# A change to a kernel

A Trainium2 kernel in raw Bass. Each change is traced through the code before it is run; then its result is given, and at the end why.

## The inputs

From the reference program:

~~~python
kernel_name = 'mk_decoder_postln_d2_seqx_r4_00c96a'
~~~

The reference program's inputs, by name, type and shape:

~~~text
x: float32 [16, 256, 256]
ctx_1024: float32 [16, 256, 256]
itok_BxSx64_0_2047: int32 [16, 256, 64]
L0_attn_W_in: float32 [256, 1024]
L0_attn_conv_w: float32 [512, 4]
L0_attn_conv_b: float32 [512]
L0_attn_W_xproj: float32 [512, 96]
L0_attn_W_dt: float32 [64, 512]
L0_attn_b_dt: float32 [512]
L0_attn_A_log: float32 [512, 16]
L0_attn_Dp: float32 [512]
L0_attn_W_out: float32 [512, 256]
L0_xattn_W_q: float32 [256, 256]
L0_xattn_W_kv_down: float32 [128, 256]
L0_xattn_W_kv_up: float32 [512, 128]
L0_xattn_W_out: float32 [256, 256]
L0_ffn_ln1_g: float32 [256]
L0_ffn_ln1_b: float32 [256]
L0_ffn_w1: float32 [1024, 256]
L0_ffn_b1: float32 [1024]
L0_ffn_ln2_g: float32 [1024]
L0_ffn_ln2_b: float32 [1024]
L0_ffn_w2: float32 [256, 1024]
L0_ffn_b2: float32 [256]
L1_attn_head_mask: float32 [16]
L1_attn_qkv_w: float32 [768, 256]
L1_attn_qkv_b: float32 [768]
L1_attn_fc_w: float32 [256, 256]
L1_attn_fc_b: float32 [256]
L1_xattn_Wq: float32 [256, 1024]
L1_xattn_Wkv: float32 [256, 2048]
L1_xattn_Wo: float32 [1024, 256]
L1_xattn_bo: float32 [256]
L1_ffn_router_w: float32 [256, 8]
L1_ffn_w_gate: float32 [8, 256, 128]
L1_ffn_w_up: float32 [8, 256, 128]
L1_ffn_w_down: float32 [8, 128, 256]
L1_ffn_ws_gate: float32 [256, 256]
L1_ffn_ws_up: float32 [256, 256]
L1_ffn_ws_down: float32 [256, 256]
~~~

## The kernel

This version passes the check below. Parts that the changes do not touch are left out, as marked.

~~~python
from contextlib import ExitStack
import numpy as np
import concourse.bass as bass
from concourse import mybir
F32 = mybir.dt.float32
BF16 = mybir.dt.bfloat16
I32 = mybir.dt.int32
ALU = mybir.AluOpType
ACT = mybir.ActivationFunctionType
AX = mybir.AxisListType.X
P = 128
B, T, D = 16, 256, 256
TT = T // P
KD = D // P
DI, NS, TAPS, RANK = 512, 16, 4, 64
M = DI // P
# ... lines 17 to 22 left out
FF = 1024
KF = FF // P
# ... lines 25 to 44 left out
def at(i, per, n):
    return i * per + n
def merged(first, second, order):
    ahead, turns = order
    pieces = {"x": first, "y": second}
    next(first), next(second)
    for _ in range(ahead):
        next(first)
# ... lines 53 to 59 left out
        self.eng, self.sem, self.i, self.per, self.n = eng, sem, i, per, 0
# ... lines 61 to 66 left out
        self.did(ins)
        self.settle()
    def close(self):
        assert self.n == self.per, f"steps per sequence: {self.n}, stated {self.per}"
X_STEPS = 55
END_STEPS = 5
DIGIT_STEPS = 8
DT_STEPS = 6
Y_STEPS = 38
A_STEPS = 5
AY_STEPS = 3
# ... lines 78 to 85 stand in the diff
    ("wq0", (P, KD, 512), F32), ("wdown0", (P, KD, P), F32), ("wk0", (P, 512), F32),
    ("wv0", (P, D), F32), ("wo0", (P, KD, D), F32),
    ("ln1g", (P, D), F32), ("ln1b", (P, D), F32), ("fb2", (P, D), F32),
    ("wq1", (P, KD, 512), F32), ("wk1", (P, KD, 512), F32), ("wv1", (P, KD, D), F32),
    ("vb1", (P, D), F32), ("wo1", (P, KD, D), F32), ("ob1", (P, D), F32),
    ("ob2", (P, D), F32), ("selx", (P, 8, P), BF16), ("tri", (P, E, E), F32),
    ("router", (P, KD, E), F32),
]
FIRST = 21
def build(nc, dram, out):
    ctx = ExitStack()
    with ctx:
        def sb(name, shape, dt=F32):
            return ctx.enter_context(nc.sbuf_tensor(name, list(shape), dt))
        def sem(name):
            return ctx.enter_context(nc.semaphore(name))
        W = {name: sb(name, shape, dt) for name, shape, dt in RESIDENT}
        w1q = sb("w1q", (P, KD, FF), BF16)
        w2q = sb("w2q", (P, KF, D), BF16)
        wide = sb("wide", (P, 6144))
        down = sb("down", (P, KM * D))
        wq2, wk2, wv2 = (wide[:, 2048 * n:2048 * n + 2048].rearrange("p (k f) -> p k f", k=KD) for n in range(3))
        wgate, wup = (wide[:, 2560 * n:2560 * n + 2560].rearrange("p (k f) -> p k f", k=KD) for n in range(2))
        wo2 = down[:, 0:8 * D].rearrange("p (k d) -> p k d", d=D)
        wmoe = down[:].rearrange("p (k d) -> p k d", d=D)
        wscale = sb("wscale", (P, 8))
        epsc = sb("epsc", (P, 1))
        onec = sb("onec", (P, 1))
        aneg = sb("aneg", (P, UNITS, 2))
        xh = sb("xh", (P, 2, TT, D))
        xTx = sb("xTx", (P, KD, T))
        xTy = sb("xTy", (P, KD, T))
        ctxT = sb("ctxT", (P, 2, KD, T))
# ... lines 119 to 125 stand in the diff
        shiftT = sb("shiftT", (P, T), BF16)
        rmax = sb("rmax", (P, TT, 2, 8))
# ... lines 128 to 135 stand in the diff
        kbp, hmp, augp = sb("kbp", (P, 2, 4)), sb("hmp", (P, 2, 4)), sb("augp", (P, 2, 4))
        qbh = sb("qbh", (P, 4))
        hmq = sb("hmq", (P, 4))
        EARLY = 11792
        RX, RY = EARLY + 5632, 9216
        region_x = sb("region_x", (P, RX))
        region_y = sb("region_y", (P, RY))
        def carve(region, size, start, shape, dt=F32):
            n = int(np.prod(shape))
            words = n if dt != BF16 else n // 2
            assert start + words <= size, (start, shape)
# ... lines 147 to 158 left out
        xc, zs, conv = in_x(EARLY, (M, T)), in_x(EARLY + 1024, (M, T)), in_x(EARLY + 2048, (M, T))
        taps = [in_x(EARLY + 3072 + 512 * k, (2, T)) for k in range(TAPS - 1)]
        yT, csb = in_x(2048, (M, T)), in_x(EARLY + 5120, (2, T))
        bsb = in_x(1536, (2, T))
        dtr = in_x(4096, (T,))
        sp_x, sp_e, sp_l = conv, in_x(EARLY + 3072, (M, T)), in_x(EARLY + 4096, (M, T))
        sp_u = in_x(0, (M, T))
# ... lines 166 to 173 left out
        fh, qb, qT, hn = in_x(0, (TT, FF)), in_x(2048, (TT, FF), BF16), in_x(3072, (KF, T), BF16), in_x(4096, (TT, D))
# ... lines 175 to 182 left out
        scratch = nc.dram_tensor("rows_of_dt", (2, 2, P, M * T), F32)
        ps = ctx.enter_context(nc.psum_tensor("ps", [P, 8, 512], F32))
        def bank(n, a=None):
            ap = ps[:, n, :]
            return ap.rearrange("p (a b) -> p a b", a=a or 2)
# ... lines 188 to 199 left out
        cnt_ps, cnt_sb, cntT, cnt_max, cntk_ps, cntk_sb = (
            sem("cnt_ps"), sem("cnt_sb"), sem("cntT"), sem("cnt_max"), sem("cntk_ps"), sem("cntk_sb"))
# ... lines 202 to 208 left out
        class Stream:
            def __init__(self, tag, sums, versions, norms):
                self.sums, self.versions, self.norms = sums, versions, norms
                self.sum_ps, self.sum_read = sem(tag + "_sum_ps"), sem(tag + "_sum_read")
                self.x_ready, self.xT_ps, self.xT_ready = sem(tag + "_x_ready"), sem(tag + "_xT_ps"), sem(tag + "_xT_ready")
                self.var_ready, self.rstd_guess = sem(tag + "_var_ready"), sem(tag + "_rstd_guess")
                self.stats, self.mv = sb(tag + "_stats", (P, TT, 2, 6)), sb(tag + "_mv", (P, TT, 2))
                self.lnv, self.rstd, self.nt = sb(tag + "_lnv", (P, TT)), sb(tag + "_rstd", (P, TT)), sb(tag + "_nt", (P, TT))
        X, Y = Stream("x", 3, 3, 5), Stream("y", 3, 2, 3)
        f_q, f_qT_ps, f_qT, f_h_ps, f_h, f_gelu = (
            sem("f_q"), sem("f_qT_ps"), sem("f_qT"), sem("f_h_ps"), sem("f_h"), sem("f_gelu"))
        r_ps, r_max, r_exp, r_w, wT_ps, wT_sb = (
# ... lines 221 to 227 stand in the diff
                self.base, self.masked, self.first_pair = base, masked, first_pair
                self.VP, self.NM = VP, NM
                if place:
                    self.QT, self.KT = place(0, (4, T)), (place(1024, (4, T)), place(other_keys, (4, T)))
                    self.PT, self.junk = place(2048, (8, TT, T)), place(2048, (8, T))
                    self.OTu = self.QT
                    self.On, self.OT = place(6144, (TT, D)), place(6656, (KD, T))
                    self.ckvT = place(7168, (T,))
                    self.rinv = sb(tag + "_rinv", (P, TT, 4, 4))
                    self.oT_ps, self.norm = sem(tag + "_oT_ps"), sem(tag + "_norm")
                    self.on_ps, self.oT = sem(tag + "_on_ps"), sem(tag + "_oT")
# ... lines 239 to 264 left out
        def _(sp):
            def store_rows(i, what, src, half):
                rows = scratch[i % 2, what][:, 512 * half:512 * half + 512]
                return sp.dma_start(rows, src[:, 2 * half:2 * half + 2].rearrange("p m t -> p (m t)"))
            def spread_rows(i, what, k, dst):
                m, e, j = k // 8, k // 4 % 2, k % 4
                first = 32 * j + 16 * e
                rows = scratch[i % 2, what][first:first + 16, T * m:T * m + T]
                return sp.dma_start(dst, rows.unsqueeze(1).to_broadcast([16, 8, T]))
# ... lines 274 to 287 left out
            def first_half(i):
# ... lines 289 to 297 left out
                for k in range(UNITS):
# ... lines 299 to 304 left out
                    if k >= SLOTS:
                        sp.wait_ge(decay_ready, at(i, UNITS, k - SLOTS + 1))
                    spread_rows(i, 0, k, dt_rep[k % SLOTS]).then_inc(rep_dt[k % SLOTS], 16)
                    yield
                    if k == 4:
                        sp.wait_ge(cnt_ps, at(i, 4, 4))
                    if k >= SLOTS and k % 4 == 3:
                        sp.wait_ge(dbx_pool, at(i, UNITS // 4, (k - SLOTS) // 4 + 1))
                    elif k >= SLOTS:
                        sp.wait_ge(dbx, at(i, 24, (k - SLOTS) // 4 * 3 + k % 4 + 1))
                    if k == 0 or k == UNITS // 2:
                        sp.wait_ge(dt_stored[1], at(i, 32, 16 if k == 0 else 32))
# ... lines 317 to 322 stand in the diff
                            load_x(i)
                yield
                sp.wait_ge(decay_ready, at(i, UNITS, UNITS))
                sp.wait_ge(dbx, at(i, 24, 24))
                sp.wait_ge(dbx_pool, at(i, UNITS // 4, UNITS // 4))
                for row, name in ((fb1, "fb1"), (ln2g, "ln2g"), (ln2b, "ln2b")):
                    sp.dma_start(row, dram[name]).then_inc(rows_loaded, 16)
                yield
                if i + 1 < B:
                    sp.wait_ge(digit_step, at(i, DIGIT_STEPS, DIGIT_STEPS))
                    load_choices(i + 1)
                    sp.wait_ge(att0.proj, at(i, 4, 4))
                    load_xT(i + 1)
            def second_half(i):
# ... lines 337 to 355 left out
                sp.wait_ge(batch_done, i + 1)
# ... lines 357 to 380 left out
        def _(pe):
            mm, tr = nc.tensor.matmul, nc.tensor.transpose
            pe.wait_ge(setup_v, 2)
            pe.wait_ge(w_first, 16 * FIRST)
            mm(ps[:, 0, 0:2], W["ones"][:], wscale[:, 0:2], start=True, stop=True).then_inc(setup_t, 1)
            pe.wait_ge(setup_v, 4)
            def x_transposed(S, ready, version, nth, b, src):
                pe.wait_ge(ready, version)
                for tt in range(TT):
                    for k in range(KD):
                        last = tr(ps[:, b, k * T + tt * P:k * T + (tt + 1) * P],
                                  src[:, tt, k * P:(k + 1) * P], W["ident"][:])
                last.then_inc(S.xT_ps, 1)
                pe.wait_ge(S.xT_ready, nth)
            def counted(i, first, last):
                for r in range(first, last):
# ... lines 397 to 400 left out
                    for q in range(32 * r, 32 * r + 32):
                        ins = mm(ps[0:32, 3, (q % 32) * 16:(q % 32) * 16 + 16],
                                 oh_hi[:, q, :], oh_lo[:, q, :], start=True, stop=True)
                    ins.then_inc(cnt_ps, 1)
            def counts_turned(i):
                yield
                pe.wait_ge(cnt_sb, at(i, 4, 4))
                psb = ps[:, 3, 0:T].bitcast(BF16)
                for lo in range(16):
                    last = tr(psb[:, lo * 32:lo * 32 + 32], cnt[0:32, :, lo], W["identb"][0:32, 0:32])
                last.then_inc(cntT, 1)
            def counts_by_key(i):
                yield
                pe.wait_ge(cnt_max, i + 1)
# ... lines 415 to 421 stand in the diff
                    for k in range(KD):
                        last = mm(bank(n)[:, m % 2, :], W["win"][:, k, m * P:(m + 1) * P],
                                  xTx[:, k, :], start=(k == 0), stop=(k == KD - 1))
                last.then_inc(xz, 1)
            def low_rank(i):
                yield
                for k in range(M):
                    pe.wait_ge(silu_x, at(i, 2, k // 2 + 1))
                    last = mm(ps[0:RANK + 2 * NS, 0, 0:T], W["wx"][:, k, :], xc[:, k, :], start=(k == 0), stop=(k == M - 1))
                last.then_inc(xdbl, 1)
                for half in range(2):
                    yield
                    if half == 0:
# ... lines 435 to 441 stand in the diff
                pe.wait_ge(silu_z, i + 1)
# ... lines 443 to 455 stand in the diff
                for n in range(UNITS // 4):
                    yield
                    if n == 0:
                        pe.wait_ge(dt_x, at(i, 2, 1))
                        if i:
                            pe.wait_ge(X.sum_read, at(i - 1, 3, 3))
                    if n == 4:
                        pe.wait_ge(y_done, at(i, 2, 1))
                    pe.wait_ge(hc_ready, at(i, UNITS, 4 * n + 4))
                    m, e = n // 2 % 2, n % 2
                    for half in range(2):
                        for j in range(4):
                            last = mm(bank(0)[32 * j:32 * j + 32, m, :], W["sely"][:, e, :],
# ... lines 469 to 472 left out
                for tt in range(TT):
                    for m in range(M):
                        last = mm(bank(1)[:, tt, :], yT[:, m, tt * P:(tt + 1) * P], W["wout"][:, m, :],
                                  start=(m == 0), stop=(m == M - 1))
                last.then_inc(X.sum_ps, 1)
            def latent(i):
# ... lines 479 to 482 left out
                for k in range(KD):
                    last = mm(ps[:, 3, 0:T], W["wdown0"][:, k, :], ctxT[:, i % 2, k, :], start=(k == 0), stop=(k == KD - 1))
# ... lines 485 to 487 left out
                for t, b in enumerate((0, 0, 2, 2)):
                    last = mm(bank(b)[:, t % 2, :], W["wk0"][:, t * P:(t + 1) * P], att0.ckvT, start=True, stop=True)
                last.then_inc(att0.proj, 1)
                for tt in range(TT):
                    last = mm(bank(3)[:, tt, :], att0.ckvT[:, tt * P:(tt + 1) * P], W["wv0"][:], start=True, stop=True)
# ... lines 493 to 496 left out
                for t, b in enumerate((1, 1, 0, 0)):
                    for k in range(KD):
                        last = mm(bank(b)[:, t % 2, :], W["wq0"][:, k, t * P:(t + 1) * P], xTx[:, k, :],
                                  start=(k == 0), stop=(k == KD - 1))
                last.then_inc(att0.proj, 1)
                yield
                pe.wait_ge(att0.evac, at(i, 3, 3))
                pe.wait_ge(att0.vevac, at(i, 1, 1))
                yield from narrow_attention(i, att0, W["wo0"], X)
            def narrow_attention(i, a, wo, S):
                b0 = a.base
                for u in range(8):
                    yield
                    t, b = u // 2, a.pair_bank(u)
                    if u == 1 and not a.masked:
                        pe.wait_ge(a.vevac, at(i, 2, 2))
                    if u >= 2:
# ... lines 514 to 521 stand in the diff
                            last = mm(ps[:, b + j, qt * T:(qt + 1) * T], a.QT[r, t, qt * P:(qt + 1) * P], a.KT[u % 2][r, t, :],
                                      start=not a.masked, stop=not a.masked or qt == TT - 1)
                    last.then_inc(a.s_ps, 1)
                yield
                pe.wait_ge(a.rmax, at(i, 8, 8))
                for qt in range(TT):
                    last = tr(ps[:, b0, qt * P:(qt + 1) * P], a.NM[:, qt, :], W["ident"][:])
                last.then_inc(a.shift_ps, 1)
                yield
                pe.wait_ge(a.shifted, i + 1)
                ready = a.weighed if a.masked else a.probs
                def scores(n):
# ... lines 534 to 536 left out
                    for kt in range(TT):
                        for j in range(2):
                            r = slice(64 * j, 64 * j + 64)
                            last = mm(ps[:, a.sT_bank(n + j), kt * T:(kt + 1) * T], a.KT[e][r, t, kt * P:(kt + 1) * P],
                                      a.QT[r, t, :], start=True, stop=True)
                            if kt == TT - 1:
                                last.then_inc(a.sT_ps, 1)
                def times_v(t):
# ... lines 545 to 547 left out
                    for kt in range(TT):
                        for g in range(4):
                            n, h = 4 * t + 2 * (g % 2) + g // 2, 4 * g + t
                            last = mm(ps[32 * g:32 * g + 32, b0, t % 2 * T:(t % 2 + 1) * T],
                                      a.VP[:, kt, 17 * h:17 * h + 32], a.PT[:, n % 8, kt, :],
                                      start=(kt == 0), stop=(kt == TT - 1))
# ... lines 554 to 564 left out
                for qt in range(TT):
                    for t in range(4):
                        last = tr(ps[:, b0 + 1 + qt, t * P:(t + 1) * P], a.OTu[:, t, qt * P:(qt + 1) * P], W["ident"][:])
                    last.then_inc(a.oT_ps, 1)
                yield
                for qt in range(TT):
                    pe.wait_ge(a.norm, at(i, 2, qt + 1))
                    for k in range(KD):
                        last = tr(ps[:, b0 + 3, k * T + qt * P:k * T + (qt + 1) * P], a.On[:, qt, k * P:(k + 1) * P],
                                  W["ident"][:])
# ... lines 575 to 577 left out
                for tt in range(TT):
                    for k in range(KD):
                        last = mm(bank(b0)[:, tt, :], a.OT[:, k, tt * P:(tt + 1) * P], wo[:, k, :],
                                  start=(k == 0), stop=(k == KD - 1))
                last.then_inc(S.sum_ps, 1)
            def ffn(i):
                more = i + 1 < B
                for n in range(2):
                    yield
                    if more:
                        if n == 0:
                            pe.wait_ge(xT_loaded, at(i + 1, 16, 16))
                            pe.wait_ge(X.sum_read, at(i, 3, 2))
                        projected(i + 1, n)
                psb = ps[:, 3, :].bitcast(BF16).rearrange("p (a b) -> p a b", b=T)
                for tt in range(TT):
# ... lines 594 to 600 stand in the diff
                if more:
                    pe.wait_ge(taps_sb, at(i + 1, 2, 2))
                for tt in range(TT):
                    if tt:
                        yield
                    for half in range(2):
                        for k in range(KD):
                            last = mm(ps[:, 2 * tt + half, :], qT[:, k, tt * P:(tt + 1) * P],
                                      w1q[:, k, half * 512:(half + 1) * 512], start=(k == 0), stop=(k == KD - 1))
                    last.then_inc(f_h_ps, 1)
                yield
                if more:
                    pe.wait_ge(f_h, at(i, TT, 2))
                    projected(i + 1, 2)
                    projected(i + 1, 3)
                    yield from low_rank(i + 1)
                    pe.wait_ge(silu_z, i + 2)
                    yield from counted(i + 1, 0, 2)
                else:
                    yield from [None] * 6
                for tt, b in enumerate((3, 2)):
                    yield
                    if more and tt == 0:
                        pe.wait_ge(cnt_sb, at(i + 1, 4, 2))
# ... lines 625 to 631 stand in the diff
                    if more and tt == 0:
                        pe.wait_ge(dt_x, at(i + 1, 2, 1))
                    pe.wait_ge(f_qT, at(i, 3, tt + 2))
                    for k in range(KF):
                        last = mm(bank(0)[:, tt, :], qT[:, k, tt * P:(tt + 1) * P], w2q[:, k, :],
                                  start=(k == 0), stop=(k == KF - 1))
                last.then_inc(X.sum_ps, 1)
                if more:
                    yield from c_and_b(i + 1)
                    yield from counted(i + 1, 2, 4)
                    yield from counts_turned(i + 1)
                else:
                    yield from [None] * 4
            def self_attention(i):
# ... lines 646 to 649 left out
                for n, (first, w) in enumerate(((4, W["wq1"]), (6, W["wk1"]))):
                    yield
                    for t in range(4):
                        for k in range(KD):
                            last = mm(bank(first + t // 2)[:, t % 2, :], w[:, k, t * P:(t + 1) * P], xTy[:, k, :],
# ... lines 655 to 658 left out
                for tt in range(TT):
                    for k in range(KD):
                        last = mm(bank(4)[:, tt, :], xTy[:, k, tt * P:(tt + 1) * P], W["wv1"][:, k, :],
# ... lines 662 to 666 left out
            def cross_attention(i):
# ... lines 668 to 671 left out
                for n, b in enumerate((5, 6, 7, 5)):
# ... lines 673 to 675 left out
                    for t in (2 * n, 2 * n + 1):
                        for k in range(KD):
                            last = mm(bank(b)[:, t % 2, :], wk2[:, k, t * P:(t + 1) * P], ctxT[:, i % 2, k, :],
                                      start=(k == 0), stop=(k == KD - 1))
                    last.then_inc(a.proj, 1)
                for n, b in enumerate((6, 7, 5, 6)):
# ... lines 682 to 686 left out
                    for k in range(KD):
                        last = mm(ps[:, b, :], ctxT[:, i % 2, k, n // 2 * P:(n // 2 + 1) * P],
# ... lines 689 to 693 left out
                for n, b in enumerate((4, 5, 6, 4)):
# ... lines 695 to 699 left out
                    for t in (2 * n, 2 * n + 1):
                        for k in range(KD):
                            last = mm(bank(b)[:, t % 2, :], wq2[:, k, t * P:(t + 1) * P], xTy[:, k, :],
# ... lines 703 to 706 left out
                for u in range(8):
                    yield
                    if u >= 2:
                        pe.wait_ge(a.rsum, at(i, 8, u - 1))
                    for qt in range(TT):
                        for g in range(2):
                            r = slice(64 * g, 64 * g + 64)
                            last = mm(ps[:, a.pair_bank(u) + g, qt * T:(qt + 1) * T], QT2[r, u, qt * P:(qt + 1) * P],
                                      KT2[r, u, :], start=True, stop=True)
                    last.then_inc(a.s_ps, 1)
                yield
# ... lines 718 to 724 stand in the diff
                def scores(n):
                    t = n // 2
                    both = [(slice(64 * g, 64 * g + 64), a.sT_bank(n + g)) for g in range(2)]
                    if n >= 2:
                        pe.wait_ge(a.probs, at(i, 16, n - 1))
                    for kt in range(TT):
                        for r, b in both:
                            mm(ps[:, b, kt * T:(kt + 1) * T], KT2[r, t, kt * P:(kt + 1) * P], QT2[r, t, :],
                               start=True, stop=False)
                        for r, b in both:
                            last = mm(ps[:, b, kt * T:(kt + 1) * T], W["selx"][r, t, :], shiftT[r, :], start=False, stop=True)
                            if kt == TT - 1:
                                last.then_inc(a.sT_ps, 1)
                def times_v(t):
# ... lines 739 to 741 left out
                    for kt in range(TT):
                        for g in range(2):
                            n, h = 2 * t + g, 8 * g + t
                            last = mm(ps[64 * g:64 * g + 64, 4, t % 2 * T:(t % 2 + 1) * T],
                                      VV[:, kt, 64 * h:64 * h + 64], PT64[:, n % WSLOTS, kt, :],
                                      start=(kt == 0), stop=(kt == TT - 1))
# ... lines 748 to 760 left out
                for tt in range(TT):
                    if tt:
                        yield
                    for k in range(8):
                        last = mm(bank(5)[:, tt, :], OT2[:, k, tt * P:(tt + 1) * P], wo2[:, k, :],
                                  start=(k == 0), stop=(k == 7))
                last.then_inc(Y.sum_ps, 1)
            def moe(i):
                yield
                x_transposed(Y, Y.x_ready, at(i, 2, 2), at(i, 3, 3), 7, xh[:, i % 2])
                for tt in range(TT):
                    for k in range(KD):
                        last = mm(ps[:, 6, tt * E:(tt + 1) * E], xTy[:, k, tt * P:(tt + 1) * P], W["router"][:, k, :],
                                  start=(k == 0), stop=(k == KD - 1))
                last.then_inc(r_ps, 1)
                def tiles(c):
                    return (8, 9) if c == 0 else (2 * c - 2, 2 * c - 1)
                def gate_or_up(c, b, w):
                    for j, f in enumerate(tiles(c)):
                        for k in range(KD):
                            last = mm(bank(b)[:, j, :], w[:, k, f * P:(f + 1) * P], xTy[:, k, :],
                                      start=(k == 0), stop=(k == KD - 1))
# ... lines 783 to 789 stand in the diff
                gate_or_up(0, 4, wgate).then_inc(gate_ps, 1)
                yield
                gate_or_up(0, 5, wup).then_inc(up_ps, 1)
                yield
                pe.wait_ge(r_exp, i + 1)
                gate_or_up(1, 6, wgate).then_inc(gate_ps, 1)
                yield
                gate_or_up(1, 7, wup).then_inc(up_ps, 1)
                yield
# ... lines 799 to 805 stand in the diff
                pe.wait_ge(moe_t, at(i, 5, 1))
                weights(1, 5).then_inc(w_ps, 1)
                yield
                pe.wait_ge(gu_silu, at(i, 5, 2))
                gate_or_up(2, 6, wgate).then_inc(gate_ps, 1)
                yield
                pe.wait_ge(moe_t, at(i, 5, 2))
                gate_or_up(2, 7, wup).then_inc(up_ps, 1)
                weights(2, 4).then_inc(w_ps, 1)
                yield
                pe.wait_ge(moe_h, at(i, 4, 1))
                gate_or_up(3, 5, wgate).then_inc(gate_ps, 1)
# ... lines 818 to 835 left out
                for tt in range(TT):
                    if tt:
                        yield
                    for n, f in enumerate(order):
                        last = mm(bank(7)[:, tt, :], mhT[:, f, tt * P:(tt + 1) * P], wmoe[:, f, :],
# ... lines 841 to 864 left out
        def _(act):
# ... lines 866 to 880 left out
            def xT_copy(S, dst, b, nth):
                act.wait_ge(S.xT_ps, nth)
                f(dst[:], bank(b), ACT.Copy).then_inc(S.xT_ready, 1)
            def count_copy(i, r):
                act.wait_ge(cnt_ps, at(i, 4, r + 1))
                f(cnt[0:32, 32 * r:32 * r + 32, :], ps[0:32, 3, :].rearrange("p (q l) -> p q l", l=16),
                  ACT.Copy).then_inc(cnt_sb, 1)
            def conv_products(i, half):
# ... lines 889 to 891 left out
                for j in range(2):
# ... lines 893 to 895 left out
                    for k in range(TAPS - 1):
                        late = TAPS - 1 - k
                        last = f(taps[k][:, j, late:T], bank(half)[:, j, 0:T - late], ACT.Copy,
# ... lines 899 to 908 left out
            def dt_rank(i):
                act.wait_ge(xdbl, at(i, 3, 1))
                f(dtr[0:RANK + 2 * NS, :], ps[0:RANK + 2 * NS, 0, 0:T], ACT.Copy).then_inc(dtr_sb, 1)
            def c_copy(i):
                act.wait_ge(xdbl, at(i, 3, 2))
                f(csb, bank(1), ACT.Copy).then_inc(c_sb, 1)
                act.wait_ge(xdbl, at(i, 3, 3))
                f(bsb, bank(2), ACT.Copy).then_inc(b_sb, 1)
            def softplus_parts(i, half):
                ms = slice(2 * half, 2 * half + 2)
                table(EXP_LN)
                act.wait_ge(dt_ps, at(i, 2, half + 1))
                for m in (2 * half, 2 * half + 1):
                    last = f(sp_x[:, m, :], bank(half)[:, m % 2, :], ACT.Identity, bias=W["bdt"][:, m:m + 1])
# ... lines 923 to 946 left out
            def latent(i, c):
                yield
                act.wait_ge(att0.proj, at(i, 4, 1))
                f(att0.ckvT, ps[:, 3, 0:T], ACT.Copy).then_inc(att0.evac, 1)
# ... lines 951 to 961 left out
                f(heads(VP0), bank(3).rearrange("p t (h d) -> p t h d", d=16), ACT.Copy).then_inc(att0.vevac, 1)
# ... lines 963 to 966 left out
                f(att0.QT[:, 0:2, :], bank(1), ACT.Copy, scale=0.25)
                f(att0.QT[:, 2:4, :], bank(0), ACT.Copy, scale=0.25).then_inc(att0.evac, 1)
                yield from narrow_attention(i, att0)
            def narrow_attention(i, a):
                b0 = a.base
                def output(t):
                    act.wait_ge(a.pv, at(i, 4, t + 1))
                    f(a.OTu[:, t, :], bank(b0)[:, t % 2, :], ACT.Copy).then_inc(a.o, 1)
# ... lines 975 to 989 left out
                f(a.OT, bank(b0 + 3), ACT.Copy).then_inc(a.oT, 1)
            def ffn(i, c):
# ... lines 992 to 1004 left out
                f(qT[:, 0:KD, :], ps[:, 3, :].bitcast(BF16).rearrange("p (k t) -> p k t", t=T)[:, 0:KD, :],
                  ACT.Copy).then_inc(f_qT, 1)
# ... lines 1007 to 1030 left out
                for tt, b in enumerate((3, 2)):
                    yield
                    act.wait_ge(f_qT_ps, at(i, 3, tt + 2))
                    f(qT[:, :, tt * P:(tt + 1) * P], ps[:, b, :].bitcast(BF16).rearrange("p (k t) -> p k t", t=P),
                      ACT.Copy).then_inc(f_qT, 1)
# ... lines 1036 to 1053 left out
            def cross_attention(i, c):
                a = att2
                for n, b in enumerate((5, 6, 7, 5)):
                    yield
                    act.wait_ge(a.proj, at(i, 12, n + 1))
                    f(KT2[:, 2 * n:2 * n + 2, :], bank(b), ACT.Copy).then_inc(a.kevac, 1)
# ... lines 1060 to 1062 left out
                for n, b in enumerate((6, 7, 5, 6)):
                    yield
                    act.wait_ge(a.proj, at(i, 12, n + 5))
                    f(VV[:, n // 2, n % 2 * 512:(n % 2 + 1) * 512], ps[:, b, :], ACT.Copy).then_inc(a.vevac, 1)
                yield
                xT_copy(Y, xTy, 7, at(i, 3, 2))
                for n, b in enumerate((4, 5, 6, 4)):
                    yield
                    act.wait_ge(a.proj, at(i, 12, n + 9))
                    f(QT2[:, 2 * n:2 * n + 2, :], bank(b), ACT.Copy, scale=0.125).then_inc(a.evac, 1)
                def output(j):
                    act.wait_ge(a.pv, at(i, 8, 2 * j + 2))
                    f(OT2[:, 2 * j:2 * j + 2, :], bank(4), ACT.Copy).then_inc(a.o, 1)
                for u in range(8):
# ... lines 1077 to 1081 left out
                    for qt in range(TT):
                        for g in range(2):
                            last = f(junk2[:, 4 * (u % 2) + 2 * qt + g], ps[:, a.pair_bank(u) + g, qt * T:(qt + 1) * T], ACT.Exp,
                                     bias=rmax[:, qt, g, u:u + 1], accum_out=rsum[:, qt, g, u:u + 1])
# ... lines 1086 to 1092 left out
                f(shiftT[:], ps[:, 4, 0:P].bitcast(BF16), ACT.Copy).then_inc(a.shifted, 1)
# ... lines 1094 to 1108 left out
            def moe(i, c):
# ... lines 1110 to 1113 left out
                act.wait_ge(r_max, i + 1)
                for tt in range(TT):
                    last = f(route[:, 0, tt, :], ps[:, 6, tt * E:(tt + 1) * E], ACT.Exp, bias=rs2[:, 0, tt:tt + 1])
                last.then_inc(r_exp, 1)
                for n, b in enumerate((4, 6, 6, 5, 4)):
                    yield
                    table(SILU_SET)
                    act.wait_ge(gate_ps, at(i, 5, n + 1))
                    if n >= 2:
                        act.wait_ge(moe_t, at(i, 5, n - 1))
                    f(sg[:, n % 2], bank(b), ACT.Silu).then_inc(gu_silu, 1)
# ... lines 1125 to 1131 stand in the diff
                for r in range(4):
                    count_copy(0, r)
                for half in range(2):
                    conv_products(0, half)
                gates(0)
                for half in range(2):
                    conv_half(0, half)
                dt_rank(0)
                for half in range(2):
                    softplus_parts(0, half)
                c_copy(0)
# ... lines 1143 to 1191 left out
        def _(v):
# ... lines 1193 to 1231 left out
            for buf, value in ((VP0, 1.0), (VP1, 1.0), (nm0, 0.0), (nm1, 0.0), (shiftb, 0.0), (wsplit, 0.0)):
# ... lines 1233 to 1273 left out
            def quantised(i, c, src, width, wcol):
# ... lines 1275 to 1280 left out
                for tt in range(TT):
# ... lines 1282 to 1284 left out
                    ts(qb[:, tt, 0:width], src[:, tt, :], -ROUND, None, ALU.add).then_inc(f_q, 1)
# ... lines 1286 to 1303 left out
            def masks(i):
# ... lines 1305 to 1307 left out
                for t in range(TT):
                    cp(as4(cntq)[:, t], counts[:, t])
                    last = ts(as4(mask)[:, t], counts[:, t], 0.0, MASKED, ALU.is_equal, ALU.mult)
                last.then_inc(cnt_max, 1)
# ... lines 1312 to 1314 left out
            def dt_half(c, i, half):
                ms = slice(2 * half, 2 * half + 2)
# ... lines 1317 to 1326 left out
            def mamba(i, c, before, dt_steps):
# ... lines 1328 to 1341 left out
                def gate(pair):
                    v.wait_ge(y_ps, at(i, 8, 4 * pair + 4))
                    y = bank(0)
                    for m in range(2):
                        c.did(stt(y[:, m, :], xc[:, 2 * pair + m, :], W["dp"][:, 2 * pair + m:2 * pair + m + 1], y[:, m, :],
# ... lines 1347 to 1387 left out
            def narrow_attention(i, c, a, copy_values):
# ... lines 1389 to 1409 left out
                for qt in range(TT):
                    v.wait_ge(a.oT_ps, at(i, 2, qt + 1))
                    o = ps[:, b0 + 1 + qt, :].rearrange("p (t g r) -> p t g r", g=4, r=32)
                    c.link(nc.vector.reciprocal(a.rinv[:, qt], o[:, :, :, 16]))
                    tt_(a.On[:, qt, :].rearrange("p (g t d) -> p t g d", g=4, t=4), o[:, :, :, 0:16],
                        a.rinv[:, qt].unsqueeze(3).to_broadcast([P, 4, 4, 16]), ALU.mult).then_inc(a.norm, 1)
# ... lines 1416 to 1486 left out
            def cross_attention(i, c):
# ... lines 1488 to 1496 left out
                part = lambda n: shiftb[:].rearrange("p q (g r) -> p q g r", r=64)[:, :, :, 8 * n:8 * n + 8]
# ... lines 1498 to 1507 left out
            def moe(i, c):
# ... lines 1509 to 1533 left out
                part = lambda n: wsplit[:, :, 8 * n:8 * n + 8]
# ... lines 1535 to 1552 left out
                yield from residual_norm(Y, i, c, 3, 3, bank(7), batch_done)
# ... lines 1554 to 1587 left out
def layouts(a):
    n = {k: np.asarray(v) for k, v in a.items()}
    def tiles(w):
        return np.ascontiguousarray(w.reshape(-1, P, w.shape[1]).transpose(1, 0, 2))
    def columns(w):
        return np.ascontiguousarray(w.reshape(-1, P).T)
    def rows(w):
        return np.ascontiguousarray(np.broadcast_to(w.reshape(1, -1), (P, w.size)))
    def heads16(w):
        o = np.zeros((w.shape[0], 4, 4, 32), w.dtype)
# ... lines 1598 to 1603 left out
    def by_unit(w):
        t = w.reshape(M, 4, 2, 16, 2, 8).transpose(3, 5, 0, 2, 1, 4)
        return np.ascontiguousarray(t).reshape(P, UNITS, 2)
# ... lines 1607 to 1610 left out
    hm = np.repeat(n["L1_attn_head_mask"], 16)
# ... lines 1612 to 1614 left out
    bf = np.dtype(mybir.dt.np(BF16))
    pick = np.zeros((P, 2), np.float32)
# ... lines 1617 to 1619 left out
    aug, selx = np.zeros((P, 4), np.float32), np.zeros((P, 8, P), np.float32)
    for t in range(4):
        aug[16 + t::32, t] = 1
    for t in range(8):
        for part in range(3):
            selx[8 * part + t::64, t] = 1
    sely = np.zeros((P, 2, 32), np.float32)
    for p in range(P):
        for s in range(2):
            sely[p, s, 16 * s + p // 8] = 1
    rep = np.zeros((P, 4, P), np.float32)
    for r in range(2 * NS):
        rep[RANK + r, r // 8, r % 8::8] = 1
    tri = np.zeros((P, E, E), np.float32)
    for e in range(E):
        tri[:, e, :e] = 1
    return {
        "x": x.reshape(B, TT, P, D),
        "xT": np.ascontiguousarray(x.transpose(0, 2, 1)).reshape(B, KD, P, T),
        "ctxT": np.ascontiguousarray(n["ctx_1024"].transpose(0, 2, 1)).reshape(B, KD, P, T),
# ... lines 1640 to 1649 stand in the diff
        "wq0": tiles(heads16(n["L0_xattn_W_q"].T)), "wdown0": tiles(n["L0_xattn_W_kv_down"].T),
        "wk0": heads16(kup[:D].T), "wv0": np.ascontiguousarray(kup[D:].T), "wo0": tiles(n["L0_xattn_W_out"].T),
        "ln1g": rows(n["L0_ffn_ln1_g"]), "ln1b": rows(n["L0_ffn_ln1_b"]), "fb1": rows(n["L0_ffn_b1"]),
        "ln2g": rows(n["L0_ffn_ln2_g"]), "ln2b": rows(n["L0_ffn_ln2_b"]), "fb2": rows(n["L0_ffn_b2"]),
        "wq1": tiles(heads16(qkv[:, 0].reshape(D, D).T)), "wk1": tiles(heads16(qkv[:, 1].reshape(D, D).T)),
        "wv1": tiles(qkv[:, 2].reshape(D, D).T),
        "qb1": per_head(qkvb[:, 0]), "kb1": per_head(qkvb[:, 1]), "hm1": per_head(hm),
        "vb1": rows(qkvb[:, 2]), "hmv1": rows(hm),
        "wo1": tiles(n["L1_attn_fc_w"].T), "ob1": rows(n["L1_attn_fc_b"]),
        "wq2": tiles(heads64(n["L1_xattn_Wq"])), "wk2": tiles(heads64(n["L1_xattn_Wkv"][:, :1024])),
        "wv2": tiles(n["L1_xattn_Wkv"][:, 1024:]), "wo2": tiles(pairs(n["L1_xattn_Wo"])), "ob2": rows(n["L1_xattn_bo"]),
        "router": tiles(n["L1_ffn_router_w"]),
        "wgate": tiles(np.concatenate([experts(n["L1_ffn_w_gate"]), n["L1_ffn_ws_gate"]], 1)),
        "wup": tiles(np.concatenate([experts(n["L1_ffn_w_up"]), n["L1_ffn_ws_up"]], 1)),
        "wmoe": tiles(np.concatenate([n["L1_ffn_w_down"].reshape(E * FE, D), n["L1_ffn_ws_down"]], 0)),
    }
def kernel(**inputs):
# ... lines 1667 to 1670 left out
    for name, a in layouts(inputs).items():
        a = np.ascontiguousarray(a)
        arrays[f"in_{name}"] = a
        dram[name] = nc.dram_tensor(f"in_{name}", a.shape, mybir.dt.from_np(a.dtype), kind="ExternalInput").ap()
# ... lines 1675 to 1678 left out
~~~

## The check

Each version is built for the chip and then run in the instruction-level simulator with its race detector on. The run must end, and the outputs must be finite and agree with the reference within bounds. A version can fail by a data race, a semaphore race, a deadlock, NaN or inf, wrong values, a read of memory that it has not written, or a refusal by the build. The simulator fills memory that was never written with NaN and refuses most reads of bytes that still belong to an earlier tile. The race detector takes semaphore waits and drains, with what follows from them, as order. Queue order serves between TensorE's matmuls and transposes, except in the row-tile case below; on another engine it does not order a compute instruction's write after an earlier compute instruction's read, whatever the distance. It also counts as data races, when nothing orders them, two engines on one PSUM bank and 32-partition quadrant, reads included; two matmuls from different row tiles of one tiling mode into one bank and quadrant; and two Pool instructions in which different Q7 cores both read or both write the same 16 partitions, the cores being counted from each operand's start partition. A wait on an engine's compute instruction covers its earlier compute instructions. Most reads of SBUF or PSUM bytes last written under another tensor's name are refused, padding included.

## Change 1, to the kernel above

~~~diff
--- before.py
+++ after.py
@@ -78,8 +78,8 @@
 RESIDENT = [
     ("win", (P, KD, 2 * DI), F32), ("convw", (P, M, TAPS), F32), ("convb", (P, M), F32),
     ("alog", (P, UNITS, 2), F32), ("wx", (P, M, RANK + 2 * NS), F32), ("rep", (P, 4, P), F32),
-    ("wdt", (RANK, DI), F32), ("bdt", (P, M), F32), ("dp", (P, M), F32),
-    ("ident", (P, P), F32), ("identb", (P, P), BF16), ("ones", (P, P), F32),
+    ("wdt", (RANK + 2 * NS, DI), F32), ("bdt", (P, M), F32), ("dp", (P, M), F32),
+    ("ident", (P, P), F32), ("identb", (P, P + 64), BF16), ("ones", (P, P), F32),
     ("iota", (P, 32), BF16), ("half", (P, 1), F32), ("sely", (P, 2, 32), F32),
     ("aug", (P, 4), F32), ("pick", (P, 2), F32), ("qb1", (P, 4), F32), ("kb1", (P, 4), F32), ("hm1", (P, 4), F32),
     ("wout", (P, M, D), F32),
@@ -119,7 +119,7 @@
         idx = sb("idx", (P, P), I32)
         cntq = sb("cntq", (P, TT, T), BF16)
         cntk = sb("cntk", (P, TT, T), BF16)
-        mask = sb("mask", (P, TT, T), BF16)
+        mask, mask_other = sb("mask", (P, TT, T), BF16), sb("mask_other", (P, TT, T), BF16)
         VP0, VP1 = sb("VP0", (P, TT, VW)), sb("VP1", (P, TT, VW))
         nm0, nm1 = sb("nm0", (P, TT, P)), sb("nm1", (P, TT, P))
         shiftb = sb("shiftb", (P, TT, P), BF16)
@@ -128,8 +128,8 @@
         rsum = sb("rsum", (P, TT, 2, 8))
         route = sb("route", (P, 5, TT, E))
         rs2 = sb("rs2", (P, 4, TT))
-        wsplit = sb("wsplit", (P, TT, 32), BF16)
-        wT = sb("wT", (32, T), BF16)
+        wsplit = sb("wsplit", (P, TT, P), BF16)
+        wT = sb("wT", (P, T), BF16)
         spare = sb("spare", (P, 32))
         small = sb("small", (P, 8, TT))
         kba = sb("kba", (P, 4))
@@ -221,7 +221,7 @@
             sem("r_ps"), sem("r_max"), sem("r_exp"), sem("r_w"), sem("wT_ps"), sem("wT_sb"))
         gate_ps, up_ps, w_ps, gu_silu, moe_t, moe_h = (
             sem("gate_ps"), sem("up_ps"), sem("w_ps"), sem("gu_silu"), sem("moe_t"), sem("moe_h"))
-        batch_done = sem("batch_done")
+        batch_done, mask_turned = sem("batch_done"), sem("mask_turned")
         b_sb, dbx_pool = sem("b_sb"), sem("dbx_pool")
         class Attention:
             def __init__(self, tag, base, masked=False, first_pair=0, VP=None, NM=None, place=None, other_keys=0):
@@ -317,6 +317,9 @@
                     spread_rows(i, 1, k, dtx_rep[k % SLOTS]).then_inc(rep_dtx[k % SLOTS], 16)
                     if k == 12:
                         yield
+                        sp.wait_ge(cnt_max, i + 1)
+                        for half in (0, 64):
+                            sp.dma_start(mask_other[64 - half:P - half], mask[half:half + 64]).then_inc(mask_turned, 16)
                         if i >= 2:
                             sp.wait_ge(stored, 16 * (i - 1))
                         if i:
@@ -415,7 +418,7 @@
                 keys = ps[:, 3, T:2 * T].bitcast(BF16).rearrange("p (k q) -> p k q", q=T)
                 for qt in range(TT):
                     for kt in range(TT):
-                        last = tr(keys[:, kt, qt * P:(qt + 1) * P], cntq[:, qt, kt * P:(kt + 1) * P], W["identb"][:])
+                        last = tr(keys[:, kt, qt * P:(qt + 1) * P], cntq[:, qt, kt * P:(kt + 1) * P], W["identb"][:, 0:P])
                 last.then_inc(cntk_ps, 1)
             def projected(i, n):
                 for m in (2 * n, 2 * n + 1):
@@ -435,7 +438,7 @@
                         pe.wait_ge(dtr_sb, i + 1)
                     for m in (2 * half, 2 * half + 1):
                         last = mm(bank(half)[:, m % 2, :], W["wdt"][:, m * P:(m + 1) * P],
-                                  dtr[0:RANK, :], start=True, stop=True)
+                                  dtr[0:RANK + 2 * NS, :], start=True, stop=True)
                     last.then_inc(dt_ps, 1)
             def c_and_b(i):
                 yield
@@ -443,13 +446,13 @@
                 pe.wait_ge(dtr_sb, i + 1)
                 pe.wait_ge(dt_x, at(i, 2, 2))
                 for half in range(2):
-                    last = mm(bank(1)[:, half, :], W["rep"][RANK:RANK + 2 * NS, 2 + half, :],
-                              dtr[RANK:RANK + 2 * NS, :], start=True, stop=True)
+                    last = mm(bank(1)[:, half, :], W["rep"][0:RANK + 2 * NS, 2 + half, :],
+                              dtr[0:RANK + 2 * NS, :], start=True, stop=True)
                 last.then_inc(xdbl, 1)
                 yield
                 for half in range(2):
-                    last = mm(bank(2)[:, half, :], W["rep"][RANK:RANK + 2 * NS, half, :],
-                              dtr[RANK:RANK + 2 * NS, :], start=True, stop=True)
+                    last = mm(bank(2)[:, half, :], W["rep"][0:RANK + 2 * NS, half, :],
+                              dtr[0:RANK + 2 * NS, :], start=True, stop=True)
                 last.then_inc(xdbl, 1)
             def mamba(i):
                 yield from counts_by_key(i)
@@ -514,8 +517,13 @@
                         pe.wait_ge(a.rmax, at(i, 8, u - 1))
                     if a.masked:
                         pe.wait_ge(cnt_max, i + 1)
-                        for j in range(2):
-                            mm(ps[:, b + j, :], W["identb"][:], mask[:].rearrange("p q k -> p (q k)"), start=True, stop=False)
+                        pe.wait_ge(mask_turned, at(i, 32, 32))
+                        for own in (True, False):
+                            for j in range(2):
+                                r = slice(64 * j, 64 * j + 64)
+                                rows, first = (mask, 0) if own else (mask_other, 64)
+                                mm(ps[:, b + j, :], W["identb"][r, first:first + P], rows[r].rearrange("p q k -> p (q k)"),
+                                   start=own, stop=False)
                     for qt in range(TT):
                         for j in range(2):
                             r = slice(64 * j, 64 * j + 64)
@@ -594,7 +602,7 @@
                     yield
                     pe.wait_ge(f_q, at(i, 4, tt + 1))
                     for k in range(KD):
-                        last = tr(psb[:, k, tt * P:(tt + 1) * P], qb[:, tt, k * P:(k + 1) * P], W["identb"][:])
+                        last = tr(psb[:, k, tt * P:(tt + 1) * P], qb[:, tt, k * P:(k + 1) * P], W["identb"][:, 0:P])
                 last.then_inc(f_qT_ps, 1)
                 yield
                 pe.wait_ge(f_qT, at(i, 3, 1))
@@ -625,7 +633,7 @@
                     pe.wait_ge(f_q, at(i, 4, tt + 3))
                     for k in range(KF):
                         last = tr(ps[:, b, :].bitcast(BF16).rearrange("p (k t) -> p k t", t=P)[:, k, :],
-                                  qb[:, tt, k * P:(k + 1) * P], W["identb"][:])
+                                  qb[:, tt, k * P:(k + 1) * P], W["identb"][:, 0:P])
                     last.then_inc(f_qT_ps, 1)
                 for tt in range(TT):
                     yield
@@ -718,7 +726,7 @@
                 pe.wait_ge(a.shift, i + 1)
                 turned_shift = ps[:, 4, 0:P].bitcast(BF16)
                 for qt in range(TT):
-                    last = tr(turned_shift[:, qt * P:(qt + 1) * P], shiftb[:, qt, :], W["identb"][:])
+                    last = tr(turned_shift[:, qt * P:(qt + 1) * P], shiftb[:, qt, :], W["identb"][:, 0:P])
                 last.then_inc(a.shift_ps, 1)
                 yield
                 pe.wait_ge(a.shifted, i + 1)
@@ -783,7 +791,7 @@
                     return last
                 def weights(c, b):
                     for j, e in enumerate(tiles(c)):
-                        last = mm(bank(b)[:, j, :], W["selx"][0:32, e, :], wT[:], start=True, stop=True)
+                        last = mm(bank(b)[:, j, :], W["selx"][:, e, :], wT[:], start=True, stop=True)
                     return last
                 yield
                 pe.wait_ge(wide_moe, at(i, 32, 32))
@@ -799,7 +807,7 @@
                 pe.wait_ge(gu_silu, at(i, 5, 1))
                 pe.wait_ge(r_w, i + 1)
                 for tt in range(TT):
-                    last = tr(ps[0:32, 4, 0:P].bitcast(BF16)[:, tt * P:(tt + 1) * P], wsplit[:, tt, :], W["identb"][:])
+                    last = tr(ps[:, 4, 0:P].bitcast(BF16)[:, tt * P:(tt + 1) * P], wsplit[:, tt, :], W["identb"][:, 0:P])
                 last.then_inc(wT_ps, 1)
                 yield
                 pe.wait_ge(wT_sb, i + 1)
@@ -1125,7 +1133,7 @@
                     if n == 1:
                         yield
                         act.wait_ge(wT_ps, i + 1)
-                        f(wT[:], ps[0:32, 4, 0:P].bitcast(BF16), ACT.Copy).then_inc(wT_sb, 1)
+                        f(wT[:], ps[:, 4, 0:P].bitcast(BF16), ACT.Copy).then_inc(wT_sb, 1)
                 yield
                 rstd_guess_of(Y, i, c, 3)
             def all_first():
@@ -1640,10 +1648,10 @@
         "idx": np.ascontiguousarray(n["itok_BxSx64_0_2047"].reshape(B, TT, P, SEL).transpose(0, 1, 3, 2)).reshape(B, P, P),
         "w1": tiles(n["L0_ffn_w1"].T), "w2": tiles(n["L0_ffn_w2"].T),
         "win": tiles(n["L0_attn_W_in"]), "wx": tiles(wx), "rep": rep,
-        "wdt": n["L0_attn_W_dt"], "wout": tiles(n["L0_attn_W_out"]),
+        "wdt": np.concatenate([n["L0_attn_W_dt"], np.zeros((2 * NS, DI), np.float32)], 0), "wout": tiles(n["L0_attn_W_out"]),
         "convw": tiles(n["L0_attn_conv_w"]), "convb": columns(n["L0_attn_conv_b"]),
         "bdt": columns(n["L0_attn_b_dt"]), "alog": by_unit(n["L0_attn_A_log"]), "dp": columns(n["L0_attn_Dp"]),
-        "ident": np.eye(P, dtype=np.float32), "identb": np.eye(P, dtype=np.float32).astype(bf),
+        "ident": np.eye(P, dtype=np.float32), "identb": np.tile(np.eye(P, dtype=np.float32), 2)[:, 0:P + 64].astype(bf),
         "iota": np.tile(np.arange(32, dtype=np.float32), (P, 1)).astype(bf),
         "half": np.repeat(np.float32([0, 16]), SEL).reshape(P, 1), "ones": np.ones((P, P), np.float32), "tri": tri,
         "aug": aug, "pick": pick, "selx": selx.astype(bf), "sely": sely,
~~~

### Trace

1. The hunks in order.
- `wdt` grows to 96 rows (RANK + 2·NS); `identb` grows to 192 columns.
- New `mask_other`, (128, 2, 256) bf16.
- `wsplit` becomes (128, 2, 128), `wT` becomes (128, 256).
- New semaphore `mask_turned`.
- SP, at k == 12: waits `cnt_max`, then two SBUF-to-SBUF DMAs from `mask` to `mask_other`, 16 each on `mask_turned`.
- Five transposes change `identb[:]` to `identb[:, 0:P]` (`counts_by_key`, two in `ffn`, the shift, `wsplit`).
- `low_rank` and `c_and_b` contract over `dtr[0:96]` instead of rows 0:64 or 64:96.
- The masked preload of banks b, b+1 becomes four 64-row matmuls after a wait on `mask_turned`.
- `weights` contracts over 128 rows of `selx` and `wT`; the transpose into bank 4 and its copy cover 128 partitions.
- Host layouts: `wdt` padded with 32 zero rows; `identb` is eye tiled twice, cut to 192 columns.

2. The 96-row contractions. Are all rows of `dtr` written? `f(dtr[0:RANK + 2 * NS, :], ps[0:RANK + 2 * NS, 0, 0:T], ACT.Copy).then_inc(dtr_sb, 1)` writes rows 0:96, and both readers wait `dtr_sb >= i + 1`. Rows 64:96 of `wdt` are zero. `rep[RANK + r, r // 8, r % 8::8] = 1` leaves rows 0:64 of `rep` zero. The added terms are finite values times zero, so the products stay. Both operands start at partition 0.

3. The wider `weights`. `selx[8 * part + t::64, t] = 1` puts ones, for expert e, at rows e, 8+e, 16+e and also 64+e, 72+e, 80+e. Does the upper copy double the weight? Row r of `wT` is column r of `wsplit`. `part = lambda n: wsplit[:, :, 8 * n:8 * n + 8]` writes 8 columns per part; the old width of 32 bounds them below 32. The setup loop lists `(wsplit, 0.0)`, so columns 64 to 87 are zero and the upper ones meet zeros. The loop body is left out. `weights` is printed with c = 1, 2, giving e = 0..3, inside the 8 planes.

4. Bank 4 in `moe`. The transpose now writes all four quadrants, columns 0:128 fp32. The Silu of n = 0 reads `bank(4)`; `pe.wait_ge(gu_silu, at(i, 5, 1))` precedes the transpose. The copy waits `wT_ps`; `pe.wait_ge(wT_sb, i + 1)` precedes `weights(2, 4)`. These waits cover whole instructions, so the wider partition range is ordered. The output is 128 bf16 elements at word-aligned starts 0 and 128.

5. Values of the preload. `identb[p, c]` is 1 where c mod 128 = p.
- own, j = 0: rows 0:64, columns 0:128: out[m] = mask[m] for m < 64, zero above.
- other, j = 0: columns 64:192, a one at c = p + 128, m = p + 64. `mask_other[0:64]` is `mask[64:128]` (half = 64), so out[64 + p] += mask[64 + p].
- own, j = 1: rows 64:128: out[p] = mask[p] for p ≥ 64.
- other, j = 1: c = p, m = p − 64; `mask_other[64:128]` is `mask[0:64]` (half = 0), so out[p − 64] += mask[p − 64].
Each bank gets the full mask. `start=own` is true once per bank, on a matmul covering 512 columns and four quadrants, so later matmuls accumulate. Bank b+j is written only from row tile 64j, as are the score matmuls with the same `r`. The numbers of banks b, b+1 are left out, and so which of the printed matmuls wrote them before u = 0.

6. Counts. Sequence 0 adds 32 to `mask_turned`; PE waits `at(0, 32, 32)` = 32; sequence 7 waits 256; sequence 15 waits 512. Can 32 be met by increments of sequence 1? Only if those DMAs issue before the two of sequence 0 complete, and then the Trainium skill's page "DMA: Bandwidth & Descriptors" warns that a shared count fills early. That depends on step 7.

7. Who last read `mask_other` before the DMAs of sequence i+1 overwrite it? The only masked reader is PE in `narrow_attention`. The counts come from `itok`, `att0` attends to `ctxT`, and the `u == 1 and not a.masked` wait fits `att0`; the construction of the attentions is left out. The masked one reads as the self-attention of the second half, which `merged` interleaves with the first half of the next sequence. So PE's reads for sequence i run beside `mamba(i + 1)`. The DMA waits `cnt_max >= i + 2`, incremented by the last instruction of `masks(i + 1)`. That function overwrites `mask` itself, which the passing code's PE read at exactly the point where `mask_other` is now read. So `masks(i + 1)` has to follow those reads through its waits (lines 1305 to 1307, left out). A wait on the score matmuls or on `rmax` of u = 7 covers the preload matmuls before them, and PE had seen 32(i+1) by then. The chain PE read, `masks(i + 1)`, `cnt_max`, DMA closes both this and step 6, as far as the printed lines go.

8. The reverse hazard: the DMAs of sequence i read `mask`; `masks(i + 1)` writes it. PE waits `mask_turned` = 32(i+1) before its reads, and `masks(i + 1)` follows those reads by step 7. The DMA read follows the write of `masks(i)` by `sp.wait_ge(cnt_max, i + 1)`.

9. Deadlock? SP at k == 12 now waits `cnt_max >= i + 1`. `mamba(i)` on PE opens with `counts_by_key(i)`, which waits the same value before any y matmul. Could DVE reach `masks(i)` only after work needing unit 13 or later? SLOTS and the DVE order are left out. PE would stand at `counts_by_key(i)` meanwhile, at the head of its phase, which points to `masks(i)` at the head of DVE's `mamba`. In the other direction, PE's masked attention of sequence i needs DMAs issued in the first half of the same sequence, long before. No `yield` is added, so `merged` keeps its turns. No cycle shows.

10. Legality and space. The DMAs are plain copies of 64 partitions, 1024 bytes each, same dtype, issued from SP, partitions taken from dim 0. Growth per partition: 1024 + 128 + 384 = 1536 bytes; `wT` and `wdt` only gain partitions. The total cannot be formed, since VW, KM, UNITS and other constants are left out; the regions alone take (17424 + 9216 + 6144)·4 = 131136 bytes.

11. No printed line yields a fault. The riskiest new access is the DMA overwrite of `mask_other` against PE's reads from the previous sequence; `sp.wait_ge(cnt_max, i + 1)` closes it through the ordering that `masks` needs for `mask`. A row-tile conflict with an earlier writer of banks b, b+1 and a space refusal remain smaller risks. The version is expected to pass.

Verdict before the run: it passes the check (chance of passing: 77 in 100).

### Result

The version passed the check. It also gave the right result on a Trainium2 chip.

## Why change 1 passed

A near version failed with a data race:

~~~text
PsumBankConflict: PSUM bank conflict (core 0): PE WRITE(ps) and the earlier PE WRITE(ps) both use PSUM bank 1, partitions 0-31, and nothing orders them: the earlier instruction is PE instruction #271 and engine PE is only synchronized with PE instructions through #269. PSUM collision: two Tensor Engine matmuls from different row tiles (stationary operands at SBUF partitions 64 and 0, tiling mode 64x128) write the same PSUM bank quadrant (partitions 0-127 and 0-127) without ordering. The PE array runs different row tiles of one tiling mode concurrently; on trn2 this is NRT error 1004 (PSUM_COLLISION) at 4 or more fp32 columns per matmul and silently wrong sums at 1-2 columns.
[cut]
~~~

From that version to this one (the hunks that bear on the fault; 5 others are left out):

~~~diff
--- before.py
+++ after.py
@@ -80,5 +80,5 @@
     ("alog", (P, UNITS, 2), F32), ("wx", (P, M, RANK + 2 * NS), F32), ("rep", (P, 4, P), F32),
     ("wdt", (RANK + 2 * NS, DI), F32), ("bdt", (P, M), F32), ("dp", (P, M), F32),
-    ("ident", (P, P), F32), ("identb", (P, P), BF16), ("ones", (P, P), F32),
+    ("ident", (P, P), F32), ("identb", (P, P + 64), BF16), ("ones", (P, P), F32),
     ("iota", (P, 32), BF16), ("half", (P, 1), F32), ("sely", (P, 2, 32), F32),
     ("aug", (P, 4), F32), ("pick", (P, 2), F32), ("qb1", (P, 4), F32), ("kb1", (P, 4), F32), ("hm1", (P, 4), F32),
@@ -120,5 +120,5 @@
         cntq = sb("cntq", (P, TT, T), BF16)
         cntk = sb("cntk", (P, TT, T), BF16)
-        mask = sb("mask", (P, TT, T), BF16)
+        mask, mask_other = sb("mask", (P, TT, T), BF16), sb("mask_other", (P, TT, T), BF16)
         VP0, VP1 = sb("VP0", (P, TT, VW)), sb("VP1", (P, TT, VW))
         nm0, nm1 = sb("nm0", (P, TT, P)), sb("nm1", (P, TT, P))
@@ -222,5 +222,5 @@
         gate_ps, up_ps, w_ps, gu_silu, moe_t, moe_h = (
             sem("gate_ps"), sem("up_ps"), sem("w_ps"), sem("gu_silu"), sem("moe_t"), sem("moe_h"))
-        batch_done = sem("batch_done")
+        batch_done, mask_turned = sem("batch_done"), sem("mask_turned")
         b_sb, dbx_pool = sem("b_sb"), sem("dbx_pool")
         class Attention:
@@ -318,4 +318,7 @@
                     if k == 12:
                         yield
+                        sp.wait_ge(cnt_max, i + 1)
+                        for half in (0, 64):
+                            sp.dma_start(mask_other[64 - half:P - half], mask[half:half + 64]).then_inc(mask_turned, 16)
                         if i >= 2:
                             sp.wait_ge(stored, 16 * (i - 1))
@@ -515,9 +518,11 @@
                     if a.masked:
                         pe.wait_ge(cnt_max, i + 1)
-                        for first in range(2):
+                        pe.wait_ge(mask_turned, at(i, 32, 32))
+                        for own in (True, False):
                             for j in range(2):
                                 r = slice(64 * j, 64 * j + 64)
-                                mm(ps[:, b + (first + j) % 2, :], W["identb"][r, :],
-                                   mask[r].rearrange("p q k -> p (q k)"), start=(first == 0), stop=False)
+                                rows, first = (mask, 0) if own else (mask_other, 64)
+                                mm(ps[:, b + j, :], W["identb"][r, first:first + P], rows[r].rearrange("p q k -> p (q k)"),
+                                   start=own, stop=False)
                     for qt in range(TT):
                         for j in range(2):
@@ -1647,5 +1652,5 @@
         "convw": tiles(n["L0_attn_conv_w"]), "convb": columns(n["L0_attn_conv_b"]),
         "bdt": columns(n["L0_attn_b_dt"]), "alog": by_unit(n["L0_attn_A_log"]), "dp": columns(n["L0_attn_Dp"]),
-        "ident": np.eye(P, dtype=np.float32), "identb": np.eye(P, dtype=np.float32).astype(bf),
+        "ident": np.eye(P, dtype=np.float32), "identb": np.tile(np.eye(P, dtype=np.float32), 2)[:, 0:P + 64].astype(bf),
         "iota": np.tile(np.arange(32, dtype=np.float32), (P, 1)).astype(bf),
         "half": np.repeat(np.float32([0, 16]), SEL).reshape(P, 1), "ones": np.ones((P, P), np.float32), "tri": tri,
~~~

The weak place is the split of the mask preload into 64-row matmuls. It holds because of `mm(ps[:, b + j, :], W["identb"][r, first:first + P], rows[r]...)` with `r = slice(64 * j, 64 * j + 64)`: bank b + j is written only from row tile 64j, like the score matmuls after it. The half of the mask that lies on the other partitions comes from `mask_other`, filled by the two SP DMAs and awaited by `pe.wait_ge(mask_turned, at(i, 32, 32))`. Columns 64:192 of the widened `identb` move it to the right output partitions.

The rule is stated in the message and in the Trainium skill's page "PSUM — Partial Sum Buffer": matmuls from different row tiles of one tiling mode must not write one bank and quadrant without synchronisation.

The near version wrote `ps[:, b + (first + j) % 2, :]`. Each bank got a matmul from partitions 0:64 and one from 64:128, with no wait between. The message shows this: stationary operands at partitions 64 and 0, mode 64x128, bank 1. The pair is likely (first = 0, j = 1) then (first = 1, j = 0), both into b + 1; the message names no source line. The earlier passing kernel preloaded with the full 128-row `W["identb"][:]`, outside the 64-row mode.

The trace in hindsight. The forecast was right. Step 5 decided it: "Bank b+j is written only from row tile 64j", with the four index mappings correct on recount. Step 5 is true, but step 7 is false where it takes the self-attention of the second half for the masked one. `pe.wait_ge(att0.vevac, at(i, 1, 1))` counts one increment per sequence, so the unmasked wait `at(i, 2, 2)` does not fit `att0`. The message also names bank 1, while the printed matmuls of `self_attention` write banks 4 to 7. The masked attention is `att0`, so PE reads the mask of sequence i in the first half of i, not beside `mamba(i + 1)`. The "long before" of step 9 falls with it: the DMAs are issued at k == 12 of the same half.

The rest of step 7 rested on the left-out waits of `masks`; steps 6 and 8 depend on it. Step 9 rested on the left-out DVE order and SLOTS, step 3 on the left-out setup loop body. The pass settles these for the checker: no race on `mask` or `mask_other`, no early count on `mask_turned`, no deadlock, no row-tile conflict with earlier writers of banks b and b + 1, and no space refusal.

To carry over. When a 128-row matmul into PSUM is split into 64-row matmuls, list for each bank the start partition of every stationary operand that writes it. One bank and quadrant must see a single row tile of that mode unless a wait or an explicit drain orders the writers.
